# A change to a kernel

A Trainium2 kernel in raw Bass. Each change is traced through the code before it is run; then its result is given, and at the end why.

## The inputs

The reference program's inputs, by name, type and shape:

~~~text
L0_attn_x: float32 [8, 512, 256]
L0_attn_qw: float32 [256, 256]
L0_attn_qb: float32 [256]
L0_attn_kw: float32 [256, 256]
L0_attn_vw: float32 [256, 256]
L0_attn_vb: float32 [256]
L0_attn_ow: float32 [256, 256]
L0_attn_ob: float32 [256]
L0_attn_lna_w: float32 [256]
L0_attn_lnb_w: float32 [256]
L0_attn_lnc_w: float32 [16]
L0_attn_lnd_w: float32 [16]
L0_attn_lqw: float32 [16, 16]
L0_attn_lqb: float32 [16]
L0_attn_lkw: float32 [16, 16]
L0_attn_lkb: float32 [16]
L0_attn_lvw: float32 [16, 16]
L0_attn_lvb: float32 [16]
L0_ffn_router_weight: float32 [32, 256]
L0_ffn_router_bias: float32 [32]
L0_ffn_gate_w: float32 [32, 128, 256]
L0_ffn_up_w: float32 [32, 128, 256]
L0_ffn_down_w: float32 [32, 256, 128]
L0_ffn_shared_gate_w: float32 [256, 256]
L0_ffn_shared_up_w: float32 [256, 256]
L0_ffn_shared_down_w: float32 [256, 256]
~~~

## The kernel

This version passes the check below. Parts that the changes do not touch are left out, as marked.

~~~python
from contextlib import ExitStack
import numpy as np
import concourse.bass as bass
from concourse import mybir
F32 = mybir.dt.float32
BF16 = mybir.dt.bfloat16
I32 = mybir.dt.int32
U16 = mybir.dt.uint16
U32 = mybir.dt.uint32
ALU = mybir.AluOpType
ACT = mybir.ActivationFunctionType
AX = mybir.AxisListType
P = 128
BATCH, CTX, D = 8, 512, 256
HEADS, HD = 16, 16
ROWS = 16
TOKENS = BATCH * CTX
TT = TOKENS // P
REST = (CTX - ROWS) // ROWS
E, I, TOPK = 32, 128, 4
GROUPS, GSIZE, TOPG = 4, 8, 2
PAIRS = TOKENS * TOPK
KC = D // P
EPS = 1e-5
MASKED = -1e30
ITERATIONS = 3
DIFF_LIMIT, DIFF_FACTOR = 0.01, 0.1
ROUTE_SCALE = 2.5
SLOT_TILES = 160
assert (PAIRS + E * (P - 1)) // P <= SLOT_TILES
GROUPS_OF_TILES = [(1, 9), (9, 17), (17, 25), (25, 32)]
CODE = 0x800
HOTS = 8
N_CONSTS = 27
STEPS = 14
WEIGHT_PARTS = 2 * TOPK + 2
EXPERTS_AT = [0, 1, 2, 3, 4, 7, 8, 9, 10, 11]
SHARED_AT = [5, 12]
FED_AT = sorted(EXPERTS_AT + SHARED_AT)
DONE_AT = sorted(EXPERTS_AT + [s + 1 for s in SHARED_AT])
NEXP, NFED = len(EXPERTS_AT), len(FED_AT)
BODIES = SLOT_TILES // NEXP
RING = 5
LAG = 2
EIDS = 12
assert BODIES * len(SHARED_AT) == TT and NEXP % RING == 0
ATT_STEPS = 4 + 6 * ITERATIONS - 1 + 3
LOGIT_STEPS = [4 + 6 * it + 2 for it in range(ITERATIONS)]
TILES_AT = [0, 0, 4, 4, 8, 3, 3, 3, 3, 3] + [0] * (ATT_STEPS - 10)
ROUTED_AT = 9
assert sum(TILES_AT) == TT - 1 and TILES_AT[ROUTED_AT]
ROOTS = [1, 1, GROUPS_OF_TILES[0], GROUPS_OF_TILES[1], HEADS, GROUPS_OF_TILES[2], GROUPS_OF_TILES[3],
         *[HEADS] * ITERATIONS, 1]
ROW_PARTS = [("lna", D), ("lnb", D), ("ob", D), ("lqb", HD), ("lkb", HD), ("lvb", HD), ("lnc", HD),
             ("lnd", HD), ("bias", E)]
ROW_AT = {}
for _name, _n in ROW_PARTS:
    ROW_AT[_name] = (sum(n for _, n in ROW_PARTS[:len(ROW_AT)]), _n)
ROW_LEN = sum(n for _, n in ROW_PARTS)
def counted(table, step):
    body, s = divmod(step, STEPS)
    return body * len(table) + sum(x < s for x in table)
def wait_count(eng, sem, body, per_body, offset):
    if isinstance(body, int):
        if body * per_body + offset > 0:
            eng.wait_ge(sem, body * per_body + offset)
    else:
        assert per_body + offset > 0
        eng.wait_ge(sem, body * per_body + offset)
def build_program(nc, x, qkvo, gate_up, down, sh_gate_up, sh_down, router, rows, cols, local, out,
                  tokens_dram, pairs_dram):
    ctx = ExitStack()
    with ctx:
        def sb(name, shape, dt=F32):
            return ctx.enter_context(nc.sbuf_tensor(name, shape, dt))
        def sem(name):
            return ctx.enter_context(nc.semaphore(name))
        bank = [ctx.enter_context(nc.psum_tensor(f"bank{i}", [P, 512], F32)) for i in range(8)]
        gu_w = sb("gu_w", [P, E, KC, 2 * I])
# ... lines 80 to 82 left out
        x_sb = sb("x_sb", [P, TT, D])
# ... lines 84 to 96 left out
        pair_at = sb("pair_at", [P, SLOT_TILES], I32)
        tok_at = sb("tok_at", [P, SLOT_TILES + RING], I32)
        eids = sb("eids", [1, BODIES, EIDS], I32)
        def row(name):
            a, n = ROW_AT[name]
            return row_sb[:, a:a + n]
        scratch = sb("scratch", [P, 4 * TOPK * D])
        def piece(k, n=1):
            return scratch[:, k * TT * E:(k + n) * TT * E]
        sc3 = piece(0).rearrange("p (t e) -> p t e", e=E)
        sel = piece(1)
        hot_b = piece(2, 2).bitcast(BF16).rearrange("p (k t e) -> p k t e", k=TOPK, e=E)
        load4 = scratch[:, :].rearrange("p (s k d) -> p s k d", s=4, k=TOPK)
        work = sb("work", [P, 3, TT * E])
        small = sb("small", [P, 7, TT * GROUPS])
        idxf = sb("idxf", [P, TT, TOPK])
        e_row = sb("e_row", [P, 8, E])
        code_u = sb("code_u", [P, TT * TOPK], U16)
        lower = sb("lower", [P, P], BF16)
# ... lines 116 to 122 left out
        def lb(k, n=1):
            return loopb[:, k * D:(k + n) * D]
# ... lines 125 to 139 left out
        stage_g = sb("stage_g", [P, NEXP], I32)
        stage_s = sb("stage_s", [P, NEXP], I32)
# ... lines 142 to 154 left out
        at_T = lb(10).rearrange("p (c t) -> p c t", c=KC)
        att_out = lb(11, 3).rearrange("p (i n) -> p i n", i=3)
        prob = lb(14, 2)
        probT = lb(16, 2).rearrange("p (j t) -> p j t", j=4)
        keys = att_mem[:, 8 * D:16 * D].rearrange("p (c h t) -> p c h t", c=KC, t=P)
        vals = lb(18, 4).rearrange("p (g n) -> p g n", g=4)
        hst = sb("hst", [P, 6, HEADS])
# ... lines 162 to 164 left out
        att_x_in = sem("att_x_in")
        x_in = [sem(f"x_in{g}") for g in range(len(GROUPS_OF_TILES))]
        small_in = sem("small_in")
        attw_in = sem("attw_in")
        expert_w_in = sem("expert_w_in")
        consts_made = sem("consts_made")
        var_ready = sem("var_ready")
        rstd_ready = sem("rstd_ready")
        norm_ready = sem("norm_ready")
        xn_ready = sem("xn_ready")
        xn_turned = sem("xn_turned")
        xnT_ready = sem("xnT_ready")
        logits_done = sem("logits_done")
        tok_stored = [sem(f"tok_stored{s}") for s in range(4)]
        att_dve = sem("att_dve")
        att_pe = sem("att_pe")
        att_exp = sem("att_exp")
        dve_seq = sem("dve_seq")
        pool_seq = sem("pool_seq")
        scores_done = sem("scores_done")
        hot_ready = sem("hot_ready")
# ... lines 186 to 193 left out
        gathered = [sem(f"gathered{k}") for k in range(RING)]
        scattered = [sem(f"scattered{k}") for k in range(RING)]
        shared_in = [sem(f"shared_in{k}") for k in range(2)]
        staged = sem("staged")
# ... lines 198 to 200 left out
        silu_done = sem("silu_done")
        hid_ready = sem("hid_ready")
        hid_turned = sem("hid_turned")
        hidT_ready = sem("hidT_ready")
        y_done = sem("y_done")
        y_ready = sem("y_ready")
        pairs_in = [sem(f"pairs_in{s}") for s in range(4)]
        added = sem("added")
        tile_summed = sem("tile_summed")
        stored = sem("stored")
        turn_ps = [bank[0][:, 0:D].rearrange("p (c t) -> p c t", c=KC),
                   bank[1][:, 0:D].rearrange("p (c t) -> p c t", c=KC)]
        logit_ps = [bank[2], bank[3]]
        att_ps = bank[4:8]
# ... lines 215 to 217 left out
        pair_tiles = pairs_dram.rearrange("(p t k) d -> p t (k d)", t=TT, k=TOPK)
# ... lines 219 to 221 left out
        def _(sp):
            sp.dma_start(x_sb[:, 0, :], x[:, 0:ROWS, :]).then_inc(att_x_in, 16)
            sp.dma_start(row_sb[:, :], rows.to_broadcast([P, ROW_LEN])).then_inc(small_in, 16)
            sp.dma_start(rt_w[:, :, :], router).then_inc(small_in, 16)
            for g, (a, b) in enumerate(GROUPS_OF_TILES):
                sp.dma_start(x_sb[:, a:b, :].rearrange("p j d -> p (j d)"),
                             x_rest[:, :, (a - 1) * D:(b - 1) * D]).then_inc(x_in[g], 16)
            for n, t in enumerate(tile_order):
                if n == TT - 1:
                    for m in range(4):
                        e = slice(8 * m, 8 * m + 8)
                        sp.dma_start(gu_w[:, e], gate_up[:, e]).then_inc(expert_w_in, 16)
                    sp.dma_start(sgu_w[:, :, :, :], sh_gate_up).then_inc(expert_w_in, 16)
                    sp.dma_start(sdn_w[:, :, :], sh_down).then_inc(expert_w_in, 16)
                sp.wait_ge(xn_ready, n + 1)
                sp.dma_start(tok_tiles[:, t, :], xn[:, n % 4, :]).then_inc(tok_stored[n % 4], 16)
            sp.wait_ge(hot_ready, 2)
            for m in range(4):
                e = slice(8 * m, 8 * m + 8)
                sp.dma_start(dn_w[:, e], down[:, e]).then_inc(expert_w_in, 16)
            for s in range(4):
                sp.wait_ge(tok_stored[s], 16 * (TT // 4))
            sp.wait_ge(tables_ready, 1)
            for w in range(2):
                sp.dma_start(xs[:, w, :], tok_tiles[:, w, :]).then_inc(shared_in[w], 16)
            with sp.Fori(1, BODIES) as body:
                for w in range(2):
                    sp.wait_ge(x_turned, (body - 1) * NFED + counted(FED_AT, SHARED_AT[w]) + 1)
                    sp.dma_start(xs[:, w, :], tok_tiles[:, bass.ds(body * 2 + w, 1), :].rearrange("p a d -> p (a d)")
                                 ).then_inc(shared_in[w], 16)
            for k in range(RING):
                sp.wait_ge(scattered[k], 16 * (SLOT_TILES // RING))
            for t in range(TT):
                if t >= 4:
                    sp.wait_ge(tile_summed, t - 3)
                sp.dma_start(load4[:, t % 4].rearrange("p k d -> p (k d)"), pair_tiles[:, t, :]
                             ).then_inc(pairs_in[t % 4], 16)
        @block.gpsimd
        def _(pool):
            made = [0]
            def const(ins):
                made[0] += 1
                ins.then_inc(consts_made, 1)
                pool.wait_ge(consts_made, made[0])
# ... lines 266 to 269 left out
            rstds = [0]
            def inverse_root(what):
                rstds[0] += 1
                pool.wait_ge(var_ready, rstds[0])
                if what == HEADS:
                    pool.tensor_tensor(hst[:, 3, :], hst[:, 2, :], half[:, 0:HEADS], ALU.pow).then_inc(rstd_ready, 1)
                else:
                    a, b = (0, 1) if what == 1 else what
                    pool.tensor_tensor(rstd[:, a:b], var_e[:, a:b], half[:, a:b], ALU.pow).then_inc(rstd_ready, 1)
            inverse_root(ROOTS[0])
            inverse_root(ROOTS[1])
            const(pool.memset(ones_f[:, :], 1.0))
            const(pool.memset(ones_b[:, :], 1.0))
            for mask, n, width in ((head_mask, HEADS // 2, HD), (quad_mask, 4, 32)):
                const(pool.memset(mask[:, :], 1.0))
                const(pool.affine_select(mask[:, :], mask[:, :], [[-width, n]], ALU.is_ge, 0.0, base=0,
                                         channel_multiplier=1))
# ... lines 287 to 303 left out
            const(pool.iota(code_u[:, :], [[1, TT * TOPK]], base=CODE, channel_multiplier=TT * TOPK,
                            allow_small_or_imprecise_dtypes=True))
            const(pool.affine_select(lower[:, :], ones_b[:, :], [[1, P]], ALU.is_gt, 0.0, base=0,
                                     channel_multiplier=-1))
            const(pool.memset(tok_at[:, SLOT_TILES:], 0))
            assert made[0] == N_CONSTS
            for what in ROOTS[2:]:
                inverse_root(what)
            for s in range(4):
                pool.wait_ge(tok_stored[s], 16 * (TT // 4))
            pool.wait_ge(tables_ready, 1)
            def gather(k, index):
                pool.indirect_dma_start(out=xg[:, k, :], out_offset=None, in_=tokens_dram,
                                        in_offset=bass.IndirectOffsetOnAxis(ap=index, axis=0)
                                        ).then_inc(gathered[k], 16)
            for k in range(RING):
                gather(k, tok_at[:, k:k + 1])
            def wait_before_dma(sem_, body, per_body, offset):
                wait_count(pool, sem_, body, per_body, offset)
                if not isinstance(body, int):
                    pool.sem_inc(pool_seq, 1)
            def stage(body, h):
                for k in range(RING):
                    wait_count(pool, gathered[k], body, 16 * 2, 16 * h if not isinstance(body, int) or body else 0)
                    wait_count(pool, scattered[k], body, 16 * 2, 16 * (h - 1))
                if not isinstance(body, int):
                    pool.sem_inc(pool_seq, 1)
                at, first = h * RING, body * NEXP + h * RING
                pool.tensor_copy(stage_g[:, at:at + RING], tok_at[:, bass.ds(first + RING, RING)]).then_inc(staged, 1)
                pool.tensor_copy(stage_s[:, at:at + RING], pair_at[:, bass.ds(first, RING)]).then_inc(staged, 1)
            def scatter(body, u):
                back, column = divmod(u, NEXP)
                wait_before_dma(y_ready, body, NFED, counted(DONE_AT, back * STEPS + EXPERTS_AT[column]) + 1)
                pool.indirect_dma_start(out=pairs_dram,
                                        out_offset=bass.IndirectOffsetOnAxis(ap=stage_s[:, column:column + 1], axis=0),
                                        in_=yb[:, column % RING, :], in_offset=None, bounds_check=PAIRS - 1,
                                        oob_is_err=False).then_inc(scattered[column % RING], 16)
            def body_of(body, first, last):
                for u, step in enumerate(EXPERTS_AT):
                    k = u % RING
                    if u == 4 and not (isinstance(body, int) and body == 0):
                        stage(body, 1)
                    if u == 9 and not last:
                        stage(body + 1, 0)
                    if k == 0:
                        wait_before_dma(staged, body, 4, 2 + 2 * (u // RING))
                    if not (last and u >= NEXP - RING):
                        wait_before_dma(x_turned, body, NFED, counted(FED_AT, step) + 1)
                        gather(k, stage_g[:, u:u + 1])
                    if not (first and u < LAG):
                        scatter(body, u - LAG)
            stage(0, 0)
            stage(0, 1)
            body_of(0, True, False)
            with pool.Fori(1, BODIES - 1) as body:
                body_of(body, False, False)
            body_of(BODIES - 1, False, True)
            for u in range(NEXP - LAG, NEXP):
                scatter(BODIES - 1, u)
        @block.scalar
        def _(act):
            act.dma_start(w4[:, :, :, :], qkvo).then_inc(attw_in, 16)
            act.dma_start(col_sb[:, :], cols).then_inc(attw_in, 16)
            act.dma_start(local_sb[:, :, :], local).then_inc(attw_in, 16)
            def normalise(n, t):
                if n >= 4:
                    act.wait_ge(tok_stored[n % 4], 16 * (n // 4))
                    act.wait_ge(xn_turned, n - 3)
                act.activation(xn[:, n % 4, :], x_sb[:, t, :], ACT.Identity, bias=shift[:, t:t + 1],
                               scale=rstd[:, t:t + 1]).then_inc(xn_ready, 1)
            def keep_turned(n):
                act.wait_ge(xn_turned, n + 1)
                if n >= 2:
                    act.wait_ge(logits_done, n - 1)
                act.activation(xnT[:, n % 2], turn_ps[n % 2], ACT.Copy).then_inc(xnT_ready, 1)
            def scores(a, b):
                for h in range(2):
                    lo, hi = max(a, 16 * h), min(b, 16 * h + 16)
                    if lo < hi:
                        act.activation(sc3[:, lo:hi, :], logit_ps[h][:, (lo - 16 * h) * E:(hi - 16 * h) * E]
                                       .rearrange("p (t e) -> p t e", e=E), ACT.Sigmoid).then_inc(scores_done, 1)
            n = exps = 0
            for step, tiles in enumerate(TILES_AT):
                for _ in range(tiles):
                    t = tile_order[n]
                    for g, (a, b) in enumerate(GROUPS_OF_TILES):
                        if t == a:
                            act.wait_ge(norm_ready, g + 1)
                    normalise(n, t)
                    if n:
                        keep_turned(n - 1)
                    n += 1
                if step == ROUTED_AT:
                    keep_turned(n - 1)
                    act.wait_ge(logits_done, TT - 1)
                    scores(1, TT)
                if step in LOGIT_STEPS:
                    act.wait_ge(att_exp, 2 * exps + 1)
                    act.activation(prob, prob, ACT.Exp, scale=float(HD) ** -0.5).then_inc(att_exp, 1)
                    exps += 1
            act.wait_ge(norm_ready, len(GROUPS_OF_TILES) + 1)
            normalise(n, 0)
            keep_turned(n)
            act.wait_ge(logits_done, TT)
            scores(0, 1)
            def keep_x(body, step):
                f = counted(FED_AT, step)
                wait_count(act, x_turned, body, NFED, f + 1)
                prev = FED_AT[(f - 2) % NFED] + (1 if FED_AT[(f - 2) % NFED] in SHARED_AT else 0)
                wait_count(act, gu_done, body, STEPS, (f - 2) // NFED * STEPS + prev + 1)
                act.activation(xT[:, f % 2], turn_ps[f % 2], ACT.Copy).then_inc(xT_ready, 1)
            def gate(body, step):
                wait_count(act, gu_done, body, STEPS, step + 1)
                wait_count(act, hid_ready, body, STEPS, step - 1)
                act.activation(silu[:, step % 2], bank[2 + step % 2][:, 0:I], ACT.Silu).then_inc(silu_done, 1)
            def body_of(body, last):
                for step in range(STEPS):
                    gate(body, step)
                    if (step + 2) % STEPS in FED_AT and not (last and step + 2 >= STEPS):
                        keep_x(body, step + 2)
            act.wait_ge(tables_ready, 1)
            keep_x(0, 0)
            keep_x(0, 1)
            body_of(0, False)
            with act.Fori(1, BODIES - 1) as body:
                body_of(body, False)
            body_of(BODIES - 1, True)
            for g, (a, b) in enumerate([(0, 1), *GROUPS_OF_TILES]):
                act.wait_ge(tile_summed, b)
                if g == 0:
                    act.dma_start(out[:, 0:ROWS, :], x_sb[:, 0, :]).then_inc(stored, 16)
                else:
                    act.dma_start(out_rest[:, :, (a - 1) * D:(b - 1) * D],
                                  x_sb[:, a:b, :].rearrange("p j d -> p (j d)")).then_inc(stored, 16)
            act.wait_ge(stored, 16 * (1 + len(GROUPS_OF_TILES)))
        @block.tensor
        def _(pe):
            pe.wait_ge(consts_made, 3)
            pe.wait_ge(small_in, 32)
            def turn(n):
                pe.wait_ge(xn_ready, n + 1)
                if n >= 2:
                    pe.wait_ge(xnT_ready, n - 1)
                for c in range(KC):
                    ins = pe.transpose(turn_ps[n % 2][:, c, :], xn[:, n % 4, c * P:(c + 1) * P], ident[:, :])
                ins.then_inc(xn_turned, 1)
            def logits(n, t):
                pe.wait_ge(xnT_ready, n + 1)
                o = logit_ps[t // 16][:, (t % 16) * E:(t % 16 + 1) * E]
                for c in range(KC):
                    ins = pe.matmul(o, xnT[:, n % 2, c, :], rt_w[:, c, :], start=(c == 0), stop=(c == KC - 1),
                                    skip_group_check=True)
                ins.then_inc(logits_done, 1)
            step, turned = [0], [0]
            def after_dve():
                for _ in range(TILES_AT[step[0]]):
                    n = turned[0]
                    turn(n)
                    if n:
                        logits(n - 1, tile_order[n - 1])
                    turned[0] += 1
                if step[0] == ROUTED_AT:
                    logits(TT - 2, tile_order[TT - 2])
                step[0] += 1
                pe.wait_ge(att_dve, step[0])
            after_dve()
            pe.wait_ge(attw_in, 48)
            for m, src in enumerate((at_a, at_b)):
                for c in range(KC):
                    ins = pe.transpose(att_ps[0][:, (m * KC + c) * P:(m * KC + c + 1) * P],
                                       src[:, c * P:(c + 1) * P], ident[:, :])
            ins.then_inc(att_pe, 1)
            after_dve()
            for m, src in ((0, 0), (1, 1), (2, 1)):
                for c in range(KC):
                    for k in range(KC):
                        ins = pe.matmul(att_ps[1 + m][:, c * P:(c + 1) * P], w4[:, m, k, c * P:(c + 1) * P],
                                        inT[:, src, k, :], start=(k == 0), stop=(k == KC - 1))
            ins.then_inc(att_pe, 1)
            after_dve()
            for m, src in ((0, at_T), (1, at_d.rearrange("p (c t) -> p c t", c=KC))):
                for c in range(KC):
                    ins = pe.matmul(att_ps[m][:, c * P:(c + 1) * P], src[:, c, :],
                                    blockw[:, 1 + m].rearrange("p h d -> p (h d)"), start=True, stop=True)
            ins.then_inc(att_pe, 1)
            after_dve()
            for c in range(KC):
                ins = pe.transpose(att_ps[2][:, c * P:(c + 1) * P], at_a[:, c * P:(c + 1) * P], ident[:, :])
            for g in range(4):
                ins = pe.matmul(att_ps[(0, 3)[g // 2]][:, (g % 2) * D:(g % 2 + 1) * D],
                                spread[:, g].rearrange("p a t -> p (a t)"), at_b, start=True, stop=True)
            ins.then_inc(att_pe, 1)
            for it in range(ITERATIONS):
                after_dve()
                for c in range(KC):
                    ins = pe.matmul(att_ps[0][:, c * P:(c + 1) * P], q_cur[:, c, :],
                                    blockw[:, 0].rearrange("p h d -> p (h d)"), start=True, stop=True)
                ins.then_inc(att_pe, 1)
                after_dve()
                for c in range(KC):
                    ins = pe.transpose(att_ps[1][:, c * P:(c + 1) * P], at_a[:, c * P:(c + 1) * P], ident[:, :])
                ins.then_inc(att_pe, 1)
                after_dve()
                for g in range(4):
                    for c in range(KC):
                        ins = pe.matmul(att_ps[2][32 * g:32 * g + 32, c * D:(c + 1) * D],
                                        at_T[:, c, 32 * g:32 * g + 32],
                                        keys[:, c, :, 32 * g:32 * g + 32], start=True, stop=True)
                ins.then_inc(att_pe, 1)
                after_dve()
                for j in range(4):
                    ins = pe.transpose(att_ps[3][:, j * P:(j + 1) * P], prob[:, j * P:(j + 1) * P], ident[:, :])
                ins.then_inc(att_pe, 1)
                after_dve()
                for g in range(4):
                    for j in range(4):
                        ins = pe.matmul(att_ps[0][32 * g:32 * g + 32, 64 * j:64 * j + 64],
                                        probT[:, j, 32 * g:32 * g + 32], vals[:, g, 64 * j:64 * j + 64],
                                        start=True, stop=True)
                ins.then_inc(att_pe, 1)
                if it < ITERATIONS - 1:
                    after_dve()
                    for c in range(KC):
                        ins = pe.transpose(att_ps[1][:, c * P:(c + 1) * P],
                                           att_out[:, it, c * P:(c + 1) * P], ident[:, :])
                    ins.then_inc(att_pe, 1)
            after_dve()
            pe.matmul(att_ps[2][:, 0:1], ones_f[:, :], dsum[:, 0:1], start=True, stop=True).then_inc(att_pe, 1)
# ... lines 532 to 552 left out
            def codes(i, first=False, last=False):
                for b in range(2):
                    pe.wait_ge(pairs_hot, i * 2 + b + 1)
                    for h in range(HOTS):
                        ins = pe.matmul(bank[0][:, 0:SLOT_TILES], hotr[:, b, :, h], hotj[:, b, :, h],
                                        start=(first and b == h == 0), stop=(last and b == 1 and h == HOTS - 1))
                    ins.then_inc(pairs_used, 1)
# ... lines 560 to 598 left out
            def turn_hid(body, step):
                wait_count(pe, hid_ready, body, STEPS, step + 1)
                wait_count(pe, hidT_ready, body, STEPS, step - 1)
                pe.transpose(bank[4 + step % 2][:, 0:P], hid[:, step % 2], ident[:, :]).then_inc(hid_turned, 1)
            def down_of(body, step, eid):
# ... lines 604 to 614 left out
                ins.then_inc(y_done, 1)
            def body_of(body, first, last):
                src = (eids[0:1, body, 0:NEXP] if isinstance(body, int)
                       else eids[0:1, bass.ds(body, 1), 0:NEXP].rearrange("p a n -> p (a n)"))
                _, ids = nc.values_load_multi_w_load_instructions(
                    src, engines=(mybir.EngineType.PE,), min_val=0, max_val=E - 1,
                    skip_runtime_bounds_check_because="clamped to E - 1 where the table is made")
                eid_of = {s: ids[u] for u, s in enumerate(EXPERTS_AT)}
                for step in range(STEPS):
                    gate_up_of(body, step, eid_of.get(step))
                    if (step + 2) % STEPS in FED_AT and not (last and step + 2 >= STEPS):
                        turn_x(body, step + 2)
                    if not (first and step < 1):
                        turn_hid(body, step - 1)
                    if not (first and step < 2):
                        down_of(body, step - 2, eid_of.get(step - 2))
# ... lines 631 to 640 left out
        def _(dve):
            done = [0]
            def seq(ins):
                done[0] += 1
                ins.then_inc(dve_seq, 1)
                dve.wait_ge(dve_seq, done[0])
            roots = [0]
            def root():
                roots[0] += 1
                dve.wait_ge(rstd_ready, roots[0])
            def ask_root(a, b):
                dve.tensor_scalar(var_e[:, a:b], mv[:, a:b, 1:2].rearrange("p t a -> p (t a)"), EPS, None, ALU.add
                                  ).then_inc(var_ready, 1)
            def shifts(a, b):
                root()
                dve.scalar_tensor_tensor(shift[:, a:b], mv[:, a:b, 0:1].rearrange("p t a -> p (t a)"), -1.0,
                                         rstd[:, a:b], ALU.mult, ALU.mult).then_inc(norm_ready, 1)
            def statistics(g):
                a, b = GROUPS_OF_TILES[g]
                dve.wait_ge(x_in[g], 16)
                seq(dve.tensor_tensor(x_sb[:, a:b, :], x_sb[:, a:b, :],
                                      row("ob").unsqueeze(1).to_broadcast([P, b - a, D]), ALU.add))
                for t in range(a, b):
                    ins = dve.bn_stats(stats[:, t, :], x_sb[:, t, :])
                seq(ins)
                for t in range(a, b):
                    ins = dve.bn_aggr(mv[:, t, :], stats[:, t, :])
                seq(ins)
                ask_root(a, b)
            def route(a, b):
                n = b - a
                TG = n * GROUPS
                dve.wait_ge(scores_done, 3 if a == 0 else 2)
                sel_ab = sel[:, a * E:b * E]
                sel3 = sel_ab.rearrange("p (t e) -> p t e", e=E)
# ... lines 676 to 693 left out
                def groups(k):
                    return small[:, k, 0:TG].rearrange("p (t g) -> p t g", g=GROUPS)
# ... lines 696 to 730 left out
            others = route(1, TT)
            def fill(parts):
                for _ in range(parts):
                    next(others, None)
            pes, exps = [0], [0]
            def to_pe(ins):
                ins.then_inc(att_dve, 1)
            def from_pe():
                pes[0] += 1
                dve.wait_ge(att_pe, pes[0])
            dve.wait_ge(att_x_in, 16)
            dve.wait_ge(small_in, 32)
            x0 = x_sb[:, 0, :]
            def centred(dst, src):
                seq(dve.bn_stats(stats[:, 0, :], src))
                seq(dve.bn_aggr(mv[:, 0, :], stats[:, 0, :]))
                ask_root(0, 1)
                root()
                seq(dve.tensor_scalar(dst, src, mv[:, 0, 0:1], rstd[:, 0:1], ALU.subtract, ALU.mult))
            centred(at_c, x0)
            centred(at_d, at_c)
            dve.wait_ge(consts_made, N_CONSTS)
            dve.wait_ge(attw_in, 48)
            centre = hst[:, 5, 0:4]
            biases = row_sb[:, ROW_AT["lqb"][0]:ROW_AT["lqb"][0] + 2 * HD].rearrange("p (m d) -> p m d", m=2)
            for k, what in enumerate((local_sb[:, 0:2, :], biases)):
                mean = centre[:, 2 * k:2 * k + 2]
                seq(dve.tensor_reduce(mean, what, AX.X, ALU.add))
# ... lines 759 to 766 left out
            to_pe(dve.tensor_tensor(at_b, at_d, row("lnb"), ALU.mult))
            statistics(0)
            from_pe()
            to_pe(dve.tensor_copy(inT[:, :, :, :].rearrange("p m c t -> p (m c t)"), att_ps[0][:, :]))
            shifts(*GROUPS_OF_TILES[0])
            statistics(1)
            shifts(*GROUPS_OF_TILES[1])
            from_pe()
            for c in range(KC):
                dve.tensor_scalar(q_cur[:, c, :], att_ps[1][:, c * P:(c + 1) * P], col_sb[:, c:c + 1], None, ALU.add)
                dve.tensor_copy(at_T[:, c, :], att_ps[2][:, c * P:(c + 1) * P])
                ins = dve.tensor_scalar(at_d[:, c * P:(c + 1) * P], att_ps[3][:, c * P:(c + 1) * P],
                                        col_sb[:, 2 + c:3 + c], None, ALU.add)
            to_pe(ins)
            from_pe()
            def heads(ap):
                return ap.rearrange("p (h d) -> p h d", d=HD)
            def per_head(ap):
                return ap.unsqueeze(2).to_broadcast([P, HEADS, HD])
            def per_dim(ap):
                return ap.unsqueeze(1).to_broadcast([P, HEADS, HD])
            def head_norm(dst, ps, bias, weight, fill_wait):
                seq(dve.tensor_tensor(heads(at_c), heads(ps), per_dim(row(bias)), ALU.add))
                seq(dve.tensor_tensor(at_d, at_c, at_c, ALU.mult))
                seq(dve.tensor_reduce(hst[:, 0, :], heads(at_d), AX.X, ALU.add))
                dve.tensor_scalar(hst[:, 2, :], hst[:, 0, :], 1.0 / HD, EPS, ALU.mult, ALU.add).then_inc(var_ready, 1)
                fill_wait()
                root()
                seq(dve.tensor_tensor(heads(at_c), heads(at_c), per_head(hst[:, 3, :]), ALU.mult))
                return dve.tensor_tensor(heads(dst), heads(at_c), per_dim(row(weight)), ALU.mult)
# ... lines 797 to 811 left out
            prob3 = prob.rearrange("p (h k) -> p h k", k=32)
            def per_row(ap):
                return ap.unsqueeze(2).to_broadcast([P, HEADS, 32])
            for it in range(ITERATIONS):
                from_pe()
                to_pe(head_norm(at_a, att_ps[0][:, 0:D], "lqb", "lnc", lambda: fill(3 if it else 0)))
                from_pe()
                to_pe(dve.tensor_copy(at_T[:, :, :].rearrange("p c t -> p (c t)"), att_ps[1][:, 0:D]))
                fill(3 if it else 0)
                from_pe()
                seq(dve.tensor_tensor(prob3, att_ps[2][:, :].rearrange("p (h k) -> p h k", k=32),
                                      batch_mask[:, :, :].rearrange("p a k -> p (a k)").unsqueeze(1).to_broadcast([P, HEADS, 32]),
                                      ALU.add))
                seq(dve.tensor_reduce(hst[:, 0, :], prob3, AX.X, ALU.max))
                exps[0] += 2
                dve.tensor_tensor(prob3, prob3, per_row(hst[:, 0, :]), ALU.subtract).then_inc(att_exp, 1)
                dve.wait_ge(att_exp, exps[0])
                to_pe(dve.tensor_reduce(hst[:, 1, :], prob3, AX.X, ALU.add))
                fill(2 if it else 0)
                from_pe()
                to_pe(dve.tensor_copy(probT[:, :, :].rearrange("p j t -> p (j t)"), att_ps[3][:, :]))
                seq(dve.reciprocal(hst[:, 4, :], hst[:, 1, :]))
                fill(2 if it else 0)
                from_pe()
                o = att_out[:, it, :]
                ins = dve.tensor_tensor(heads(o), heads(att_ps[0][:, 0:D]), per_head(hst[:, 4, :]), ALU.mult)
                if it < ITERATIONS - 1:
                    to_pe(ins)
                    from_pe()
                    to_pe(dve.tensor_tensor(q_cur[:, :, :].rearrange("p c t -> p (c t)"),
                                            q_cur[:, :, :].rearrange("p c t -> p (c t)"), att_ps[1][:, 0:D], ALU.add))
                else:
                    seq(ins)
            for _ in others:
                pass
            seq(dve.tensor_tensor(at_b, att_out[:, 1, :], att_out[:, 0, :], ALU.subtract))
            to_pe(dve.tensor_reduce(dsum[:, 0:1], at_b, AX.X, ALU.add, apply_absolute_value=True))
            from_pe()
# ... lines 850 to 858 left out
            seq(dve.tensor_tensor(at_a, x0, row("ob"), ALU.add))
# ... lines 860 to 908 left out
            def hot_pairs(i, first=False):
                for b in range(2):
                    if not first:
                        dve.wait_ge(pairs_used, i * 2 + b - 1)
                    g = (slice(b * HOTS, b * HOTS + HOTS) if first else bass.ds(i * (2 * HOTS) + b * HOTS, HOTS))
                    def by(column, n):
                        return column.unsqueeze(1).to_broadcast([P, n, HOTS])
                    dve.tensor_tensor(hotr[:, b], iota_b[:, 0:P, :], by(slot_b[:, 0, g], P), ALU.is_equal
                                      ).then_inc(rows_hot, 1)
                    dve.tensor_tensor(hotj[:, b], iota_b[:, :, :], by(slot_b[:, 1, g], SLOT_TILES), ALU.is_equal)
                    dve.wait_ge(rows_hot, i * 2 + b + 1)
                    dve.tensor_tensor(hotr[:, b], hotr[:, b], by(codes_b[:, g], P), ALU.mult).then_inc(pairs_hot, 1)
# ... lines 921 to 949 left out
            def hidden(body, step):
                wait_count(dve, silu_done, body, STEPS, step + 1)
                wait_count(dve, hid_turned, body, STEPS, step - 1)
                dve.tensor_tensor(hid[:, step % 2], silu[:, step % 2], bank[2 + step % 2][:, I:2 * I], ALU.mult
                                  ).then_inc(hid_ready, 1)
            def keep_hid(body, step):
                wait_count(dve, hid_turned, body, STEPS, step + 1)
                wait_count(dve, y_done, body, STEPS, step - 1)
                dve.tensor_copy(hidT[:, step % 2], bank[4 + step % 2][:, 0:P]).then_inc(hidT_ready, 1)
            def keep_y(body, step):
# ... lines 960 to 972 left out
                else:
                    u = EXPERTS_AT.index(s) + NEXP * (step // STEPS)
                    wait_count(dve, scattered[u % RING], body, 16 * NEXP // RING, 16 * (u // RING))
                    dve.tensor_copy(yb[:, u % RING, :], ps).then_inc(y_ready, 1)
            def body_of(body, first):
                for step in range(STEPS):
                    hidden(body, step)
                    if not (first and step < 1):
                        keep_hid(body, step - 1)
                    if not (first and step < 2):
                        keep_y(body, step - 2)
                    if first and 1 <= step <= WEIGHT_PARTS:
                        weights(step - 1)
# ... lines 986 to 989 left out
            keep_y(BODIES - 1, STEPS - 2)
            keep_y(BODIES - 1, STEPS - 1)
            for t in range(0, TT, 2):
                for k in range(TOPK):
                    for tile in (t, t + 1):
                        if k == 0:
                            dve.wait_ge(pairs_in[tile % 4], 16 * (tile // 4 + 1))
                        else:
                            dve.wait_ge(added, t * (TOPK - 1) + (k - 1) * 2 + tile - t + 1)
                        ins = dve.scalar_tensor_tensor(x_sb[:, tile, :], load4[:, tile % 4, k, :],
                                                       wts[:, tile, k:k + 1], x_sb[:, tile, :], ALU.mult, ALU.add)
                        ins.then_inc(added if k < TOPK - 1 else tile_summed, 1)
def kernel(**inputs):
    import concourse.bacc as bacc
    from concourse.bass_utils import run_bass_kernel_spmd
    a = {n.replace("L0_attn_", "").replace("L0_ffn_", ""): np.asarray(v) for n, v in inputs.items()}
    def chunked(w):
        w = w.reshape(*w.shape[:-2], -1, P, w.shape[-1])
        return np.ascontiguousarray(np.moveaxis(w, -2, 0))
    gate_up = np.concatenate([a["gate_w"], a["up_w"]], axis=1).transpose(0, 2, 1)
    shared = np.concatenate([a["shared_gate_w"].reshape(2, I, D), a["shared_up_w"].reshape(2, I, D)],
                            axis=1).transpose(0, 2, 1)
    wide = {"lna": "lna_w", "lnb": "lnb_w", "lnc": "lnc_w", "lnd": "lnd_w", "bias": "router_bias"}
    arrays = {
        "in_x": np.ascontiguousarray(a["x"]),
        "in_qkvo": chunked(np.stack([a[n].T for n in ("qw", "kw", "vw", "ow")])),
        "in_gate_up": chunked(gate_up),
        "in_down": np.ascontiguousarray(a["down_w"].transpose(2, 0, 1)),
        "in_sh_gate_up": chunked(shared),
        "in_sh_down": chunked(a["shared_down_w"].T),
        "in_router": chunked(a["router_weight"].T),
        "in_rows": np.concatenate([a[wide.get(n, n)] for n, _ in ROW_PARTS])[None],
        "in_cols": np.ascontiguousarray(np.concatenate([a["qb"].reshape(KC, P), a["vb"].reshape(KC, P)]).T),
        "in_local": np.ascontiguousarray(
            np.stack([np.tile(a[n].T, (P // HD, 1)) for n in ("lqw", "lkw", "lvw")], axis=1)),
    }
    nc = bacc.Bacc("TRN2", target_bir_lowering=False, num_devices=1)
    args = [nc.dram_tensor(n, v.shape, mybir.dt.from_np(v.dtype), kind="ExternalInput").ap()
            for n, v in arrays.items()]
    out = nc.dram_tensor("out", (BATCH, CTX, D), F32, kind="ExternalOutput").ap()
    tokens_dram = nc.dram_tensor("tokens_dram", (TOKENS, D), F32).ap()
    pairs_dram = nc.dram_tensor("pairs_dram", (PAIRS, D), F32).ap()
    build_program(nc, *args, out, tokens_dram, pairs_dram)
    r = run_bass_kernel_spmd(nc, [arrays], core_ids=[0])
    return r.results[0]["out"]
~~~

## The check

Each version is built for the chip and then run in the instruction-level simulator with its race detector on. The run must end, and the outputs must be finite and agree with the reference within bounds. A version can fail by a data race, a semaphore race, a deadlock, NaN or inf, wrong values, a read of memory that it has not written, or a refusal by the build. The simulator fills memory that was never written with NaN and refuses most reads of bytes that still belong to an earlier tile.

## Change 1, to the kernel above

~~~diff
--- before.py
+++ after.py
@@ -29,6 +29,9 @@
 SLOT_TILES = 160
 assert (PAIRS + E * (P - 1)) // P <= SLOT_TILES
 GROUPS_OF_TILES = [(1, 9), (9, 17), (17, 25), (25, 32)]
+POOL_GROUP = 2
+OUT_GROUPS = [(0, 1), (1, 9), (9, 17), (17, 25), (25, 29), (29, 32)]
+LOADS = 8
 CODE = 0x800
 HOTS = 8
 N_CONSTS = 27
@@ -41,13 +44,13 @@
 NEXP, NFED = len(EXPERTS_AT), len(FED_AT)
 BODIES = SLOT_TILES // NEXP
 RING = 5
-LAG = 2
+LAG = 3
 EIDS = 12
 assert BODIES * len(SHARED_AT) == TT and NEXP % RING == 0
 ATT_STEPS = 4 + 6 * ITERATIONS - 1 + 3
 LOGIT_STEPS = [4 + 6 * it + 2 for it in range(ITERATIONS)]
-TILES_AT = [0, 0, 4, 4, 8, 3, 3, 3, 3, 3] + [0] * (ATT_STEPS - 10)
-ROUTED_AT = 9
+TILES_AT = [0, 0, 8, 8, 8, 1, 2, 2, 2] + [0] * (ATT_STEPS - 9)
+ROUTED_AT = 8
 assert sum(TILES_AT) == TT - 1 and TILES_AT[ROUTED_AT]
 ROOTS = [1, 1, GROUPS_OF_TILES[0], GROUPS_OF_TILES[1], HEADS, GROUPS_OF_TILES[2], GROUPS_OF_TILES[3],
          *[HEADS] * ITERATIONS, 1]
@@ -106,7 +109,8 @@
         sc3 = piece(0).rearrange("p (t e) -> p t e", e=E)
         sel = piece(1)
         hot_b = piece(2, 2).bitcast(BF16).rearrange("p (k t e) -> p k t e", k=TOPK, e=E)
-        load4 = scratch[:, :].rearrange("p (s k d) -> p s k d", s=4, k=TOPK)
+        load4 = gu_w[:, 0:2 * LOADS].rearrange("p (s e) c i -> p s (e c i)", s=LOADS
+                                               ).rearrange("p s (k d) -> p s k d", k=TOPK)
         work = sb("work", [P, 3, TT * E])
         small = sb("small", [P, 7, TT * GROUPS])
         idxf = sb("idxf", [P, TT, TOPK])
@@ -168,6 +172,7 @@
         attw_in = sem("attw_in")
         expert_w_in = sem("expert_w_in")
         consts_made = sem("consts_made")
+        bias_added = sem("bias_added")
         var_ready = sem("var_ready")
         rstd_ready = sem("rstd_ready")
         norm_ready = sem("norm_ready")
@@ -176,7 +181,7 @@
         xnT_ready = sem("xnT_ready")
         logits_done = sem("logits_done")
         tok_stored = [sem(f"tok_stored{s}") for s in range(4)]
-        att_dve = sem("att_dve")
+        att_ready = sem("att_ready")
         att_pe = sem("att_pe")
         att_exp = sem("att_exp")
         dve_seq = sem("dve_seq")
@@ -204,7 +209,7 @@
         hidT_ready = sem("hidT_ready")
         y_done = sem("y_done")
         y_ready = sem("y_ready")
-        pairs_in = [sem(f"pairs_in{s}") for s in range(4)]
+        pairs_in = [sem(f"pairs_in{s}") for s in range(LOADS)]
         added = sem("added")
         tile_summed = sem("tile_summed")
         stored = sem("stored")
@@ -252,10 +257,10 @@
             for k in range(RING):
                 sp.wait_ge(scattered[k], 16 * (SLOT_TILES // RING))
             for t in range(TT):
-                if t >= 4:
-                    sp.wait_ge(tile_summed, t - 3)
-                sp.dma_start(load4[:, t % 4].rearrange("p k d -> p (k d)"), pair_tiles[:, t, :]
-                             ).then_inc(pairs_in[t % 4], 16)
+                if t >= LOADS:
+                    sp.wait_ge(tile_summed, t - LOADS + 1)
+                sp.dma_start(load4[:, t % LOADS].rearrange("p k d -> p (k d)"), pair_tiles[:, t, :]
+                             ).then_inc(pairs_in[t % LOADS], 16)
         @block.gpsimd
         def _(pool):
             made = [0]
@@ -276,8 +281,6 @@
                 else:
                     a, b = (0, 1) if what == 1 else what
                     pool.tensor_tensor(rstd[:, a:b], var_e[:, a:b], half[:, a:b], ALU.pow).then_inc(rstd_ready, 1)
-            inverse_root(ROOTS[0])
-            inverse_root(ROOTS[1])
             const(pool.memset(ones_f[:, :], 1.0))
             const(pool.memset(ones_b[:, :], 1.0))
             for mask, n, width in ((head_mask, HEADS // 2, HD), (quad_mask, 4, 32)):
@@ -307,8 +310,15 @@
                                      channel_multiplier=-1))
             const(pool.memset(tok_at[:, SLOT_TILES:], 0))
             assert made[0] == N_CONSTS
-            for what in ROOTS[2:]:
+            for what in ROOTS:
                 inverse_root(what)
+                if what == GROUPS_OF_TILES[0]:
+                    a, b = GROUPS_OF_TILES[POOL_GROUP]
+                    pool.wait_ge(small_in, 32)
+                    pool.wait_ge(x_in[POOL_GROUP], 16)
+                    pool.tensor_tensor(x_sb[:, a:b, :], x_sb[:, a:b, :],
+                                       row("ob").unsqueeze(1).to_broadcast([P, b - a, D]),
+                                       ALU.add).then_inc(bias_added, 1)
             for s in range(4):
                 pool.wait_ge(tok_stored[s], 16 * (TT // 4))
             pool.wait_ge(tables_ready, 1)
@@ -322,15 +332,6 @@
                 wait_count(pool, sem_, body, per_body, offset)
                 if not isinstance(body, int):
                     pool.sem_inc(pool_seq, 1)
-            def stage(body, h):
-                for k in range(RING):
-                    wait_count(pool, gathered[k], body, 16 * 2, 16 * h if not isinstance(body, int) or body else 0)
-                    wait_count(pool, scattered[k], body, 16 * 2, 16 * (h - 1))
-                if not isinstance(body, int):
-                    pool.sem_inc(pool_seq, 1)
-                at, first = h * RING, body * NEXP + h * RING
-                pool.tensor_copy(stage_g[:, at:at + RING], tok_at[:, bass.ds(first + RING, RING)]).then_inc(staged, 1)
-                pool.tensor_copy(stage_s[:, at:at + RING], pair_at[:, bass.ds(first, RING)]).then_inc(staged, 1)
             def scatter(body, u):
                 back, column = divmod(u, NEXP)
                 wait_before_dma(y_ready, body, NFED, counted(DONE_AT, back * STEPS + EXPERTS_AT[column]) + 1)
@@ -341,10 +342,6 @@
             def body_of(body, first, last):
                 for u, step in enumerate(EXPERTS_AT):
                     k = u % RING
-                    if u == 4 and not (isinstance(body, int) and body == 0):
-                        stage(body, 1)
-                    if u == 9 and not last:
-                        stage(body + 1, 0)
                     if k == 0:
                         wait_before_dma(staged, body, 4, 2 + 2 * (u // RING))
                     if not (last and u >= NEXP - RING):
@@ -352,8 +349,6 @@
                         gather(k, stage_g[:, u:u + 1])
                     if not (first and u < LAG):
                         scatter(body, u - LAG)
-            stage(0, 0)
-            stage(0, 1)
             body_of(0, True, False)
             with pool.Fori(1, BODIES - 1) as body:
                 body_of(body, False, False)
@@ -401,6 +396,14 @@
                     act.wait_ge(att_exp, 2 * exps + 1)
                     act.activation(prob, prob, ACT.Exp, scale=float(HD) ** -0.5).then_inc(att_exp, 1)
                     exps += 1
+                if step + 1 in LOGIT_STEPS:
+                    act.wait_ge(att_pe, step + 1)
+                    act.activation(at_T[:, :, :].rearrange("p c t -> p (c t)"), att_ps[1][:, 0:D], ACT.Copy
+                                   ).then_inc(att_ready, 1)
+                if step - 1 in LOGIT_STEPS:
+                    act.wait_ge(att_pe, step + 1)
+                    act.activation(probT[:, :, :].rearrange("p j t -> p (j t)"), att_ps[3][:, :], ACT.Copy
+                                   ).then_inc(att_ready, 1)
             act.wait_ge(norm_ready, len(GROUPS_OF_TILES) + 1)
             normalise(n, 0)
             keep_turned(n)
@@ -416,26 +419,39 @@
                 wait_count(act, gu_done, body, STEPS, step + 1)
                 wait_count(act, hid_ready, body, STEPS, step - 1)
                 act.activation(silu[:, step % 2], bank[2 + step % 2][:, 0:I], ACT.Silu).then_inc(silu_done, 1)
+            def stage(body, h):
+                for k in range(RING):
+                    wait_count(act, gathered[k], body, 16 * 2, 16 * h if not isinstance(body, int) or body else 0)
+                    wait_count(act, scattered[k], body, 16 * 2, 16 * (h - 1))
+                at, first = h * RING, body * NEXP + h * RING
+                act.activation(stage_g[:, at:at + RING], tok_at[:, bass.ds(first + RING, RING)], ACT.Copy).then_inc(staged, 1)
+                act.activation(stage_s[:, at:at + RING], pair_at[:, bass.ds(first, RING)], ACT.Copy).then_inc(staged, 1)
             def body_of(body, last):
                 for step in range(STEPS):
                     gate(body, step)
                     if (step + 2) % STEPS in FED_AT and not (last and step + 2 >= STEPS):
                         keep_x(body, step + 2)
+                    if step + 2 == EXPERTS_AT[NEXP // 2 - 1] and not (isinstance(body, int) and body == 0):
+                        stage(body, 1)
+                    if step + 2 == EXPERTS_AT[NEXP - 1] and not last:
+                        stage(body + 1, 0)
             act.wait_ge(tables_ready, 1)
+            stage(0, 0)
+            stage(0, 1)
             keep_x(0, 0)
             keep_x(0, 1)
             body_of(0, False)
             with act.Fori(1, BODIES - 1) as body:
                 body_of(body, False)
             body_of(BODIES - 1, True)
-            for g, (a, b) in enumerate([(0, 1), *GROUPS_OF_TILES]):
+            for g, (a, b) in enumerate(OUT_GROUPS):
                 act.wait_ge(tile_summed, b)
                 if g == 0:
                     act.dma_start(out[:, 0:ROWS, :], x_sb[:, 0, :]).then_inc(stored, 16)
                 else:
                     act.dma_start(out_rest[:, :, (a - 1) * D:(b - 1) * D],
                                   x_sb[:, a:b, :].rearrange("p j d -> p (j d)")).then_inc(stored, 16)
-            act.wait_ge(stored, 16 * (1 + len(GROUPS_OF_TILES)))
+            act.wait_ge(stored, 16 * len(OUT_GROUPS))
         @block.tensor
         def _(pe):
             pe.wait_ge(consts_made, 3)
@@ -465,7 +481,7 @@
                 if step[0] == ROUTED_AT:
                     logits(TT - 2, tile_order[TT - 2])
                 step[0] += 1
-                pe.wait_ge(att_dve, step[0])
+                pe.wait_ge(att_ready, step[0])
             after_dve()
             pe.wait_ge(attw_in, 48)
             for m, src in enumerate((at_a, at_b)):
@@ -658,8 +674,11 @@
             def statistics(g):
                 a, b = GROUPS_OF_TILES[g]
                 dve.wait_ge(x_in[g], 16)
-                seq(dve.tensor_tensor(x_sb[:, a:b, :], x_sb[:, a:b, :],
-                                      row("ob").unsqueeze(1).to_broadcast([P, b - a, D]), ALU.add))
+                if g == POOL_GROUP:
+                    dve.wait_ge(bias_added, 1)
+                else:
+                    seq(dve.tensor_tensor(x_sb[:, a:b, :], x_sb[:, a:b, :],
+                                          row("ob").unsqueeze(1).to_broadcast([P, b - a, D]), ALU.add))
                 for t in range(a, b):
                     ins = dve.bn_stats(stats[:, t, :], x_sb[:, t, :])
                 seq(ins)
@@ -734,12 +753,13 @@
                     next(others, None)
             pes, exps = [0], [0]
             def to_pe(ins):
-                ins.then_inc(att_dve, 1)
+                ins.then_inc(att_ready, 1)
             def from_pe():
                 pes[0] += 1
                 dve.wait_ge(att_pe, pes[0])
+            def by_scalar():
+                pes[0] += 1
             dve.wait_ge(att_x_in, 16)
-            dve.wait_ge(small_in, 32)
             x0 = x_sb[:, 0, :]
             def centred(dst, src):
                 seq(dve.bn_stats(stats[:, 0, :], src))
@@ -749,6 +769,7 @@
                 seq(dve.tensor_scalar(dst, src, mv[:, 0, 0:1], rstd[:, 0:1], ALU.subtract, ALU.mult))
             centred(at_c, x0)
             centred(at_d, at_c)
+            dve.wait_ge(small_in, 32)
             dve.wait_ge(consts_made, N_CONSTS)
             dve.wait_ge(attw_in, 48)
             centre = hst[:, 5, 0:4]
@@ -770,7 +791,6 @@
             to_pe(dve.tensor_copy(inT[:, :, :, :].rearrange("p m c t -> p (m c t)"), att_ps[0][:, :]))
             shifts(*GROUPS_OF_TILES[0])
             statistics(1)
-            shifts(*GROUPS_OF_TILES[1])
             from_pe()
             for c in range(KC):
                 dve.tensor_scalar(q_cur[:, c, :], att_ps[1][:, c * P:(c + 1) * P], col_sb[:, c:c + 1], None, ALU.add)
@@ -778,6 +798,7 @@
                 ins = dve.tensor_scalar(at_d[:, c * P:(c + 1) * P], att_ps[3][:, c * P:(c + 1) * P],
                                         col_sb[:, 2 + c:3 + c], None, ALU.add)
             to_pe(ins)
+            shifts(*GROUPS_OF_TILES[1])
             from_pe()
             def heads(ap):
                 return ap.rearrange("p (h d) -> p h d", d=HD)
@@ -815,8 +836,7 @@
             for it in range(ITERATIONS):
                 from_pe()
                 to_pe(head_norm(at_a, att_ps[0][:, 0:D], "lqb", "lnc", lambda: fill(3 if it else 0)))
-                from_pe()
-                to_pe(dve.tensor_copy(at_T[:, :, :].rearrange("p c t -> p (c t)"), att_ps[1][:, 0:D]))
+                by_scalar()
                 fill(3 if it else 0)
                 from_pe()
                 seq(dve.tensor_tensor(prob3, att_ps[2][:, :].rearrange("p (h k) -> p h k", k=32),
@@ -827,9 +847,7 @@
                 dve.tensor_tensor(prob3, prob3, per_row(hst[:, 0, :]), ALU.subtract).then_inc(att_exp, 1)
                 dve.wait_ge(att_exp, exps[0])
                 to_pe(dve.tensor_reduce(hst[:, 1, :], prob3, AX.X, ALU.add))
-                fill(2 if it else 0)
-                from_pe()
-                to_pe(dve.tensor_copy(probT[:, :, :].rearrange("p j t -> p (j t)"), att_ps[3][:, :]))
+                by_scalar()
                 seq(dve.reciprocal(hst[:, 4, :], hst[:, 1, :]))
                 fill(2 if it else 0)
                 from_pe()
@@ -837,9 +855,11 @@
                 ins = dve.tensor_tensor(heads(o), heads(att_ps[0][:, 0:D]), per_head(hst[:, 4, :]), ALU.mult)
                 if it < ITERATIONS - 1:
                     to_pe(ins)
+                    fill(1 if it else 2)
                     from_pe()
                     to_pe(dve.tensor_tensor(q_cur[:, :, :].rearrange("p c t -> p (c t)"),
                                             q_cur[:, :, :].rearrange("p c t -> p (c t)"), att_ps[1][:, 0:D], ALU.add))
+                    fill(1 if it else 2)
                 else:
                     seq(ins)
             for _ in others:
@@ -993,10 +1013,10 @@
                 for k in range(TOPK):
                     for tile in (t, t + 1):
                         if k == 0:
-                            dve.wait_ge(pairs_in[tile % 4], 16 * (tile // 4 + 1))
+                            dve.wait_ge(pairs_in[tile % LOADS], 16 * (tile // LOADS + 1))
                         else:
                             dve.wait_ge(added, t * (TOPK - 1) + (k - 1) * 2 + tile - t + 1)
-                        ins = dve.scalar_tensor_tensor(x_sb[:, tile, :], load4[:, tile % 4, k, :],
+                        ins = dve.scalar_tensor_tensor(x_sb[:, tile, :], load4[:, tile % LOADS, k, :],
                                                        wts[:, tile, k:k + 1], x_sb[:, tile, :], ALU.mult, ALU.add)
                         ins.then_inc(added if k < TOPK - 1 else tile_summed, 1)
 def kernel(**inputs):
~~~

### Trace

1. Hunks in the diff's order:
   - Constants `POOL_GROUP`, `OUT_GROUPS`, `LOADS = 8`; `LAG` 2 to 3; `TILES_AT` and `ROUTED_AT` changed.
   - `load4` moves from `scratch` to `gu_w[:, 0:16]`.
   - Semaphores: `bias_added` new, `att_dve` becomes `att_ready`, `pairs_in` has 8 entries.
   - SP: the pair loads cycle over 8 slots.
   - Pool: all roots run after the constants; it adds `ob` to `x_sb` tiles 17..24; its `stage` is removed.
   - ACT: copies `att_ps[1]` to `at_T` and `att_ps[3]` to `probT`, runs `stage`, and stores by `OUT_GROUPS`.
   - PE: waits on `att_ready`.
   - DVE: `statistics` waits for `bias_added` for group 2; `by_scalar` replaces two wait-and-copy pairs; the `small_in` wait, `shifts(*GROUPS_OF_TILES[1])` and the `fill` calls move; the final sums use `LOADS`.

2. Does the new `load4` have the right shape, and is it free? Sixteen experts split as s=8, e=2 give 2*2*256 = 1024 floats, which is k=4 by d=256. SP loads only after `sp.wait_ge(scattered[k], 16 * (SLOT_TILES // RING))`, 512 on each of five. Each scatter waits for `y_ready`, which follows the PE's down product, and that follows the hidden value made from the gate product. Hence every expert read of `gu_w` precedes the loads. `gate_up_of` and `down_of` are partly left out. For slot reuse, t=8 waits for `tile_summed` 1, and t=31 waits for 24, which frees tile 23 in slot 7. DVE waits for `pairs_in[t % 8]` at 16*(t//8+1), which ends at 64. Closed.

3. `TILES_AT` sums to 8+8+8+1+2+2+2 = 31, and `TILES_AT[8]` is 2. Could the earlier tiles block? Group 0 is needed at PE step 2, and its `shifts` follows the second `to_pe`. Group 1 is needed at step 3; its `shifts` now stands after `to_pe(ins)` number 3 and before the `from_pe` for 3, so no cycle forms. Groups 2 and 3 are needed at steps 4 and 5. Their DVE calls are in left-out lines ahead of the iteration loop, whose first `from_pe` waits for the PE work of step 4. They therefore depend on no later PE work that these tiles block. `tile_order` is unseen; the printed group waits match ascending order.

4. Pool roots: `ROOTS[0]` now comes after 27 constants, none of whose printed lines waits for DVE. The request order is unchanged. For the bias add, pool waits for `small_in` 32 and `x_in[2]` 16 and then increments `bias_added`; DVE's `bn_stats` of group 2 waits for it. Both operands are F32 in SBUF, legal for Pool. The moved DVE `small_in` wait stands before the first `row(...)` read, and the only loaded input that `centred` reads is `x0`, guarded by `att_x_in`.

5. `att_ready` has two incrementing engines. Can an increment meet the wrong wait? For it=0, DVE makes 6 with `at_a`, and PE transposes and raises `att_pe` to 6. ACT step 5 passes `act.wait_ge(att_pe, step + 1)` = 6, copies, and makes 7. PE step 6 waits for 7 and raises `att_pe` to 7. DVE's `pes` is then 6 by `by_scalar` and 7 by `from_pe`, so its next increment, 8, comes after that. PE step 7 transposes `prob`, and ACT step 7 waits for 8 and makes 9. PE step 8 waits for 9, and DVE's `from_pe` waits for `att_pe` 9. The middle trip shifts by 6 and the last by 12. The order is a chain, so no semaphore race.

6. Could ACT block itself? Step 5 runs one tile, then waits for `att_pe` 6. PE step 5 runs `turn(24)` and `logits(23)`, which need `xn_ready` 25 and `xnT_ready` 24, both made by ACT before its wait. At step 6, `logits(24)` needs `keep_turned(24)`, issued before the `att_exp` wait. No cycle. `fill(2)` at it=0 waits for `scores_done` 2, which ACT makes at step 8 with no DVE increment later than those already issued.

7. PSUM banks: ACT reads bank 5 or bank 7 while PE turns tiles in banks 0 and 1 and does logits in 2 and 3. PE's next write to bank 5 or 7 lies behind the `att_ready` chain. No collision.

8. Removed blocks took waits with them. Before the change, DVE ran `to_pe(dve.tensor_reduce(hst[:, 1, :], prob3, AX.X, ALU.add))`, then `from_pe()` for `att_pe` 8, the `probT` copy, and `seq(dve.reciprocal(hst[:, 4, :], hst[:, 1, :]))`. PE raises 8 only after `att_ready` 8, which is the completion of the reduce. That wait covered `hst[:, 1, :]`.
   After the change, the reduce is followed by `by_scalar()`, whose body is only `pes[0] += 1`, and then at once by the reciprocal. Does anything wait between them? `fill(2 if it else 0)` now comes after the reciprocal. `seq` places its wait after its own instruction. `to_pe` only increments. The preceding `att_exp` wait is before the reduce. Nothing orders them.

9. Does queue order on the Vector engine close this? The Trainium skill's VectorE page states that the DRAIN does not make a same-engine read-after-write safe without a semaphore, and reports a stale read of a short statistic from `tensor_reduce` by the next operation. Here a [128, 16] reduce result is read by the very next instruction. The kernel's own style agrees: `seq` after each stage of `centred`, a `rows_hot` wait inside `hot_pairs`, and an `added` wait between sums. The unordered pair exists for it = 0, 1 and 2.

10. The other removed `from_pe` (6) covered `at_a`; the next DVE work waits for 7. No local read was left open there.

11. `stage` on ACT: body b, h=1 waits for `gathered` 32b+16 and `scattered` 32b. The last scatter of the previous body is pool's u=2, needing only work from before ACT step 2. `stage(body + 1, 0)` waits for `scattered` 32b+16; scatter 4 is issued at u=7. Both can be met. LAG 3 is below RING 5, so `yb` reuse also proceeds. Copying int32 through fp32 is exact for token indices; the largest pad value in `pair_at` is unseen.

12. `OUT_GROUPS` covers 0..31 and the final wait is 96. It holds.

13. Weighing: one fault stands, present on every schedule, namely the reciprocal reading `hst[:, 1, :]` with no wait on the reduce that writes it. It is met in the first attention iteration, before the staging and load changes run. The forecast is a data race on `hst`, reported by the race detector.

Verdict before the run: it fails with a data race (chance of passing: 5 in 100).

### Result

The version failed with a data race.

~~~text
RaceCondition: Single-core race (core 0)
READ(hst) without proper synchronization with prior op WRITE(hst) which is DVE instruction #126, but this READ is only synchronized with DVE instructions through #125.
Prior Instruction I-3150 : DVE TensorReduce wait:S[att_exp]>=2 out=[dt.float32@hst_set+16:[[96, 128], [1, 16]]] in=[dt.float32@loopb_set+3584:[[5632, 128], [32, 16], [1, 32]]] op=AluOpType.add axis=AxisListType.X  update:S[att_ready]++1
Current Instruction I-3151 : DVE Reciprocal out=[dt.float32@hst_set+64:[[96, 128], [1, 16]]] in=[dt.float32@hst_set+16:[[96, 128], [1, 16]]]  update:S[dve_seq]++1
~~~

## Trying a fix

Steps 8 and 9 found this: I-3151, the DVE Reciprocal, reads hst at +16, which I-3150, the TensorReduce and DVE instruction #126, writes, while the read is synchronized only through #125. A wait for the `att_ready` increment of I-3150 is missing; placed before the reciprocal it keeps `by_scalar` and the ACT copies.

~~~diff
--- before.py
+++ after.py
@@ -849,4 +849,5 @@
                 to_pe(dve.tensor_reduce(hst[:, 1, :], prob3, AX.X, ALU.add))
                 by_scalar()
+                dve.wait_ge(att_ready, pes[0])
                 seq(dve.reciprocal(hst[:, 4, :], hst[:, 1, :]))
                 fill(2 if it else 0)
~~~

After `by_scalar()`, `pes[0]` is 8, 14 and 20, the counts that the three reduces bring `att_ready` to. Each wait therefore covers the reduce. The next increment, by ACT, follows `att_pe` 8, 14 or 20 and so the counted increments, which leaves no semaphore race or cycle. The risk is a later fault hidden so far: ACT's dynamic `stage` without the `sem_inc`, or a dependency in a left-out line. The printed counts there close, so a pass is more likely. Chance of passing: 84 in 100.

The patched version passed the check.

The pass confirms that waiting for the reduce's own `att_ready` count orders the reciprocal in all three iterations; the patched version was not run on a chip. This cures the fault. It gives up only the issue of the reciprocal before the reduce completes; the ACT copies and `by_scalar` stay. Moving the reciprocal below the following `from_pe()` would mend it too. That 8, 14 and 20 are the reduces' counts rests partly on left-out calls before the loop.

## Why change 1 failed

The rule that decides the case comes from the Trainium skill's VectorE page and is enforced by the detector: the DRAIN does not make a same-engine read-after-write safe without a semaphore. Before the change, the removed `from_pe()` supplied that order, since PE raised its count only after the reduce had completed.

The page measured stale `tensor_reduce` statistics used as the next instruction's scalar operand, and stale tails of a tile just written. A chip would therefore likely be harmed too; this exact pair is not run on one.

The trace in hindsight. The forecast before change 1 ran was right. Step 8 decided it, by listing what the removed `from_pe()` had protected and finding that `by_scalar()` emits nothing; step 9 supplied the rule for the engine. The groups 2 and 3 calls in step 3, the expert products in step 2 and the pad values in step 11 rest on left-out lines. The patched version's pass shows that the simulator accepts the `load4` move, the shared `att_ready`, the ACT staging, the later Pool roots and the six `OUT_GROUPS` together. It settles nothing about these on a chip.

To carry over. When a wait-and-copy pair moves to another engine, list every later access, read or write, that the removed wait also ordered, such as a reduce result read by the next Vector instruction, and find what orders it now.
